# A change to a kernel

A Trainium2 kernel in raw Bass. Each change is traced through the code before it is run; then its result is given, and at the end why.

## The inputs

From the reference program:

~~~python
kernel_name = 'mk_vit_tower_d1_tok_img256_r4_248e32'
~~~

The reference program's inputs, by name, type and shape:

~~~text
x: float32 [32, 64, 64, 64]
L0_tok_ln_q_w: float32 [64]
L0_tok_ln_q_b: float32 [64]
L0_tok_Wq: float32 [64, 64]
L0_tok_ln_kv_w: float32 [64]
L0_tok_ln_kv_b: float32 [64]
L0_tok_Wkv: float32 [128, 64]
L0_tok_proj_w: float32 [64, 64]
L0_tok_proj_b: float32 [64]
L0_attn_Wx: float32 [64, 128]
L0_attn_bx: float32 [128]
L0_attn_Wbc: float32 [64, 256]
L0_attn_bbc: float32 [256]
L0_attn_Wd: float32 [64, 128]
L0_attn_bd: float32 [128]
L0_attn_Wy: float32 [128, 64]
L0_attn_by: float32 [64]
L0_ffn_w1s: float32 [255, 64]
L0_ffn_b1s: float32 [255]
L0_ffn_w2s: float32 [255, 64, 64]
L0_ffn_b2s: float32 [255, 64]
~~~

## The kernel

This version passes the check below. Parts that the changes do not touch are left out, as marked.

~~~python
import numpy as np
import concourse.bass as bass
from concourse import mybir
from contextlib import ExitStack
F32 = mybir.dt.float32
F32R = mybir.dt.float32r
ALU = mybir.AluOpType
ACT = mybir.ActivationFunctionType
AX = mybir.AxisListType
P = 128
B, C, HW = 32, 64, 64
S = 4
TH = HW // S
TOK = TH * TH
NP = S * S
HEADS = 8
HD = C // HEADS
PIX = HW * HW
TILES = B // 2
CH = 512
NCH = PIX // CH
ORDER = [0, 4, 2, 6, 1, 5, 3, 7]
EPS = 1e-5
NX = 3
# ... lines 25 to 27 left out
def front(nc, ctx, banks, x):
    f = {}
    for slot, parts in ((1, (("w_p", (4, N_ST), F32), ("w_d", (2, N_ST), F32), ("w_y", (C,), F32), ("b_p", (5,), F32), ("top_d", (1,), F32), ("top", (1,), F32),
                             ("eps", (1,), F32), ("part_above", (2,), F32), ("xn2", (2, TOK), F32), ("mag", (2 * TOK,), F32), ("decay", (2, 2 * TOK), F32),
# ... lines 32 to 37 left out
        for name, shape, dt in parts:
            n = int(np.prod(shape))
# ... lines 40 to 49 left out
    f["proj"] = banks.enter_context(nc.psum_tensor("s_proj", [P, 2, CH], F32))
    for n in ("delta", "ln2"):
        f["bank_" + n] = banks.enter_context(nc.psum_tensor("s_" + n, [P, CH], F32))
    for n in ("zeroed loaded negated parts mask centred2 squared2 var2 ln2 rstd2 norm2 proj_bx proj_c proj_d "
# ... lines 54 to 57 left out
def half(b):
    return slice(C * b, C * b + C)
def tokenizer(nc, ctx, A, h1, avg, cen, x, f):
    def sb(name, shape, dt=F32):
        return ctx.enter_context(nc.sbuf_tensor(name, shape, dt))
    def bank(name):
        return ctx.enter_context(nc.psum_tensor(name, [P, CH], F32))
    def sem(name):
        return ctx.enter_context(nc.semaphore(name))
    x_v = A["x"].rearrange("(t b) c h w -> t (b c) (h w)", b=2)
# ... lines 68 to 71 left out
    half_px = sb("half_px", [P, TH, 2, HW])
    quarter_px = sb("quarter_px", [P, TH, HW])
    pre1 = sb("pre1", [P, 1024])
    pre2 = sb("pre2", [P, TH, HW])
# ... lines 76 to 80 left out
    mx = sb("mx", [P, 2 * TH])
    sm = sb("sm", [P, 2 * TH])
    rc = sb("rc", [P, 2 * TH])
    q4 = sb("q4", [P, 2, TH, HW])
    rs2 = sb("rs2", [P, 2 * TOK])
    rq = sb("rq", [P, TOK])
    qs = sb("qs", [P, TOK])
    w_ld = sb("w_ld", [P, 4, P])
    w_sc = sb("w_sc", [P, 3, P])
    w_kv = sb("w_kv", [P, 2, P])
    w_out = sb("w_out", [P, P])
    gq = sb("gq", [P, P])
    vec = sb("vec", [P, 8])
# ... lines 94 to 97 left out
    eps = sb("eps", [P, 1])
    b_k = [f["proj"][:, i, :] for i in range(2)]
    b_v = [f["bank_delta"], f["bank_ln2"]]
    b_a = ctx.enter_context(nc.psum_tensor("b_a", [P, 2, CH], F32))
    b_s, b_x = bank("b_s"), bank("b_x")
    x_in = [sem(f"x_in{i}") for i in range(NX)]
    names = (
        "px_halved px_quartered pooled pooled_squared pooled_biased q_moments q_mean_sq q_var q_ln q_rstd q_product "
        "q_scaled q_ready squared moments square_sums kv_mean_sq kv_var kv_clamped kv_ln kv_rstd kv_product v_copied "
# ... lines 107 to 128 stand in the diff
    @block.gpsimd
    def _(pool):
        g = nc.gpsimd
        n = [0]
        def step(ins):
            ins.then_inc(masks, 1)
            n[0] += 1
            pool.wait_ge(masks, n[0])
        def band(view, fill_outside, lo_base, lo_pat, lo_mul, hi_base, hi_pat, hi_mul):
# ... lines 138 to 141 left out
        step(g.memset(avg[:, :], 1.0 / C))
        for m in range(2):
            v = avg[:, C * m:C * m + C]
            band(v, 0.0, -C * m, [[0, C]], 1, C * m + C - 1, [[0, C]], -1)
# ... lines 146 to 148 left out
        step(g.tensor_tensor(cen[:, :], cen[:, :], avg[:, :], ALU.subtract))
# ... lines 150 to 153 left out
            band(v, 0.0, 0, [[-HD, 16]], 1, HD - 1, [[HD, 16]], -1)
        step(g.memset(msel[:, :, :], 0.0))
        for e in range(2):
            for b in range(2):
                v = msel[:, e, 16 * e + 8 * b:16 * e + 8 * b + 8]
                step(g.memset(v, 1.0 / C))
                band(v, 0.0, -C * b, [[0, 8]], 1, C * b + C - 1, [[0, 8]], -1)
        step(g.memset(e_sw[:, :, :], 1.0))
        for b in range(2):
# ... lines 163 to 199 stand in the diff
        return x[s, t % NX, CH * j:CH * j + CH]
    LO, HI = slice(0, C), slice(C, P)
    SPLIT, FIRST, SECOND = 2, slice(0, CH // 2), slice(CH // 2, CH)
    def spread_bank(t, i):
        return f["proj"] if t == TILES - 1 and i % 2 else b_a
    def slot_free(eng, tile):
        eng.wait_ge(done["kv_product"], NCH * (tile + 1))
        eng.wait_ge(done["moments"], tile + 1)
        eng.wait_ge(done["squared"], 4 * (tile + 1))
# ... lines 209 to 212 left out
    def _(sp):
        for t in range(NX, TILES):
            sp.wait_ge(done["kv_product"], NCH * (t - NX + 1))
            sp.wait_ge(done["moments"], t - NX + 1)
            sp.wait_ge(done["squared"], 4 * (t - NX + 1))
            sp.wait_ge(done["pooled"], t - NX + 1)
            sp.dma_start(x[:, t % NX, :], x_v[t, :, :]).then_inc(x_in[t % NX], 16)
        loaded = f["is_loaded"]
        slot_free(sp, TILES - 3)
        w = A["scan_weights"].rearrange("c (k n) -> c k n", k=4)
        for b in range(2):
            sp.dma_start(f["w_p"][half(b), :, :], w).then_inc(loaded, 16)
        sp.dma_start(f["b_p"][:, 0:4], A["scan_biases"]).then_inc(loaded, 16)
        for b in range(2):
            sp.dma_start(f["b_p"][half(b), 4:5], A["L0_attn_by"].rearrange("(c o) -> c o", o=1)).then_inc(loaded, 16)
        sp.dma_start(f["w_y"][:, :], A["L0_attn_Wy"]).then_inc(loaded, 16)
        sp.wait_ge(f["is_zeroed"], ZEROED)
        slot_free(sp, TILES - 2)
        for b in range(2):
            sp.dma_start(f["w_d"][half(b), b, :], w[:, 3, :]).then_inc(loaded, 16)
        for b in range(2):
            sp.dma_start(f["b1"][C * b:C * b + 3, 0:NODES], A["b1r"].broadcast_to([3, NODES])).then_inc(loaded, 16)
            sp.dma_start(f["w1"][half(b), 0:NODES], A["w1T"]).then_inc(loaded, 16)
    @block.scalar
    def _(act):
        a = nc.scalar
        def square(t, part):
            if not live(t):
# ... lines 241 to 246 stand in the diff
                         ACT.Square).then_inc(done["squared"], 1)
        def pool_square(t):
            if not live(t):
                return
            act.wait_ge(done["pooled"], t + 1)
            if t > 0:
                act.wait_ge(done["q_moments"], t)
            a.activation(rs2[:, TOK:2 * TOK], rs2[:, 0:TOK], ACT.Square, scale=NP ** -0.5).then_inc(done["pooled_squared"], 1)
        def pool_bias(t):
# ... lines 256 to 261 stand in the diff
                return
            act.wait_ge(done["q_moments"], t + 1)
            if t > 0:
                act.wait_ge(done["q_scaled"], t)
            a.activation(rq[:, :], b_x[:, 0:TOK], ACT.Square).then_inc(done["q_mean_sq"], 1)
        def q_ln(t):
            if not live(t):
                return
            act.wait_ge(done["q_var"], t + 1)
            a.activation(rq[:, :], rq[:, :], ACT.Ln, bias=eps[:, :]).then_inc(done["q_ln"], 1)
        def q_rstd(t):
            if not live(t):
                return
            act.wait_ge(done["q_ln"], t + 1)
            a.activation(rq[:, :], rq[:, :], ACT.Exp, scale=-0.5).then_inc(done["q_rstd"], 1)
        def q_final(t):
            if not live(t):
# ... lines 279 to 285 stand in the diff
                         qs[:, :].rearrange("p (n s) -> p n s", s=1).broadcast_to([P, TOK, S]),
                         ACT.Identity, bias=vec[:, 5:6]).then_inc(done["q_ready"], 1)
        def kv_mean(t):
            if not live(t):
                return
            act.wait_ge(done["moments"], t + 1)
            if t > 0:
                act.wait_ge(done["kv_var"], t)
# ... lines 294 to 299 left out
        def kv_ln(t):
# ... lines 301 to 303 left out
            a.activation(rkv[:, :], rkv[:, :], ACT.Ln, bias=eps[:, :]).then_inc(done["kv_ln"], 1)
        def kv_rstd(t):
# ... lines 306 to 308 left out
            a.activation(rkv[:, :], rkv[:, :], ACT.Exp, scale=-0.5).then_inc(done["kv_rstd"], 1)
        def copy_v(t, n):
            if not live(t):
                return
            act.wait_ge(done["kv_product"], NCH * t + n + 1)
            if t > 1:
                act.wait_ge(done["va_ready"], 4 * (t - 2) + n // 2 + 1)
            a.activation(v_sb[:, t % 2, n, :], b_v[n % 2][:, :], ACT.Copy).then_inc(done["v_copied"], 1)
        def softmax_exp(t):
            if not live(t):
# ... lines 319 to 332 stand in the diff
            kv_rstd(t - 2)
            copy_v(t - 2, 7)
            q_rstd(t - 1)
            copy_v(t - 1, 0)
            q_final(t - 1)
            square(t - 1, 2)
            softmax_exp(t - 2)
            copy_v(t - 1, 1)
# ... lines 341 to 353 left out
        mag, sq2, r2, b_p, eps2 = (f[n] for n in "mag sq2 r2 b_p eps".split())
# ... lines 355 to 360 left out
        a.activation(r2[:, :], r2[:, :], ACT.Exp, scale=-0.5).then_inc(f["is_rstd2"], 1)
        act.wait_ge(f["is_negated"], 1)
        act.wait_ge(f["is_proj_d"], 1)
        a.activation(mag[:, :], b_d[:, :], ACT.Relu, scale=-1.0, bias=f["top_d"][:, :]).then_inc(f["is_below_top"], 1)
        act.wait_ge(f["is_below_top"], 1)
        a.activation(mag[:, :], mag[:, :], ACT.Exp, scale=-1.0, bias=f["top"][:, :]).then_inc(f["is_exp_delta"], 1)
# ... lines 367 to 369 left out
        a.activation(f["decay"][:, 0, :], mag[:, :], ACT.Exp, scale=-1.0).then_inc(f["is_decayed"], 1)
# ... lines 371 to 373 left out
        a.activation(f["om"][:, 0, :], f["decay"][:, 0, :], ACT.Identity, scale=-1.0, bias=1.0).then_inc(f["is_one_minus"], 1)
# ... lines 375 to 378 left out
        a.activation(r2[:, :], r2[:, :], ACT.Exp, scale=-0.5).then_inc(f["is_rstd2"], 1)
# ... lines 380 to 382 left out
    def _(pool):
        g = nc.gpsimd
        H2 = TH // 2
        def halve(t, h):
            if not 0 < t < TILES:
                return
            pool.wait_ge(x_in[t % NX], 16 * (t // NX + 1))
            v = x[:, t % NX, :].rearrange("p (h s w) -> p h s w", s=S, w=HW)
            s = slice(H2 * h, H2 * h + H2)
            if t > 1:
                pool.wait_ge(done["px_quartered"], 2 * (t - 2) + h + 1)
            g.tensor_tensor(half_px[:, s, :, :], v[:, s, 0:2, :], v[:, s, 2:4, :], ALU.add).then_inc(done["px_halved"], 1)
        def quarter(t, h):
            if not 0 < t < TILES:
                return
            s = slice(H2 * h, H2 * h + H2)
            pool.wait_ge(done["px_halved"], 2 * t + h - 1)
            if t > 1:
                pool.wait_ge(done["pooled"], t)
            g.tensor_tensor(quarter_px[:, s, :], half_px[:, s, 0, :], half_px[:, s, 1, :], ALU.add).then_inc(done["px_quartered"], 1)
        def fold_rows(t, e):
# ... lines 404 to 406 left out
            v = va[:, 4 * e:4 * e + 4, :].rearrange("p j (h s w) -> p (j h) s w", s=S, w=HW)
# ... lines 408 to 410 left out
            g.tensor_tensor(p1, v[:, :, 0:2, :], v[:, :, 2:4, :], ALU.add).then_inc(done["halved"], 1)
        def fold_row(t, e):
# ... lines 413 to 419 left out
            g.tensor_tensor(dst, p1[:, :, :, 0, :], p1[:, :, :, 1, :], ALU.add).then_inc(done["quartered"], 1)
        def fold_pairs(t):
# ... lines 422 to 424 left out
            if t > 0:
                pool.wait_ge(done["folded"], t)
            p2 = pre2[:, :, :].rearrange("p h (w u) -> p (h w) u", u=S)
            g.tensor_tensor(pre3[:, :, :], p2[:, :, 0:2], p2[:, :, 2:4], ALU.add).then_inc(done["paired"], 1)
        def fold_last(t):
# ... lines 430 to 434 left out
            g.tensor_tensor(pre4[:, :], pre3[:, :, 0], pre3[:, :, 1], ALU.add).then_inc(done["folded"], 1)
        def part_masks():
# ... lines 437 to 440 left out
            for b in range(2):
                for k in range(2):
                    pool.wait_ge(mask, n)
                    g.affine_select(out=above[:, k:2], in_=above[:, k:2], compare_op=ALU.not_equal, fill=0.0, base=-C * b - k, pattern=[[0, 2 - k]], channel_multiplier=1).then_inc(mask, 1)
# ... lines 445 to 459 left out
    def _(v):
# ... lines 461 to 463 left out
        def pool_last(t):
# ... lines 465 to 470 left out
            d.tensor_reduce(rs2[:, 0:TOK], quarter_px[:, :, :].rearrange("p h (w u) -> p (h w) u", u=S), AX.X, ALU.add).then_inc(done["pooled"], 1)
        def qk_mul(t, n):
# ... lines 473 to 480 left out
            d.tensor_tensor(qk[:, slot(n), :].rearrange("p (h s w) -> p h s w", s=S, w=HW),
                            b_k[n % 2][:, :].rearrange("p (h s w) -> p h s w", s=S, w=HW),
                            q4[:, t % 2, 2 * j:2 * j + 2, :].rearrange("p h (o w) -> p h o w", o=1).broadcast_to([P, 2, S, HW]),
                            ALU.mult).then_inc(done["qk_ready"], 1)
        def va_mul(t, i):
# ... lines 486 to 494 left out
            d.tensor_tensor(va[:, at:at + 3:2, :], spread_bank(t, i)[:, :, :], v_sb[:, t % 2, n:n + 2, :], ALU.mult).then_inc(done["va_ready"], 1)
# ... lines 496 to 503 left out
        hs = lambda a, h: a[:, 256 * h:256 * h + 256].rearrange("p (s w u) -> p s w u", s=S, u=S)
        hb = lambda a, h: a[:, TH * h:TH * h + TH].rearrange("p (a w u) -> p a w u", a=1, u=1).broadcast_to([P, S, TH, S])
        def scale_scores(t):
# ... lines 507 to 510 left out
            d.tensor_tensor(b_s[:, :], b_s[:, :], rkv[:, :], ALU.mult).then_inc(done["scores_scaled"], 1)
        def scores_max(t):
# ... lines 513 to 515 left out
            d.tensor_reduce(mx[:, :].rearrange("p (h w) -> p h w", w=TH),
                            b_s[:, :].rearrange("p (h s w u) -> p h w s u", h=2, s=S, u=S), AX.XY, ALU.max).then_inc(done["scores_max"], 1)
        def shift_scores(t):
# ... lines 519 to 521 left out
            for h in range(2):
                d.tensor_tensor(hs(b_s, h), hs(b_s, h), hb(mx, h), ALU.subtract).then_inc(done["scores_shifted"], 1)
        def sum_exps(t):
# ... lines 525 to 527 left out
            d.tensor_reduce(sm[:, :].rearrange("p (h w) -> p h w", w=TH),
                            b_s[:, :].rearrange("p (h s w u) -> p h w s u", h=2, s=S, u=S), AX.XY, ALU.add).then_inc(done["exp_sum"], 1)
        def scale_exps(t):
# ... lines 531 to 533 left out
            d.tensor_tensor(b_s[:, :], b_s[:, :], rkv[:, :], ALU.mult).then_inc(done["exps_scaled"], 1)
# ... lines 535 to 539 left out
        def weigh(t):
# ... lines 541 to 546 left out
            for h in range(2):
                d.tensor_tensor(hs(a_sb, h), hs(b_s, h), hb(rc, h), ALU.mult).then_inc(done["weights"], 1)
        def q_var(t):
# ... lines 550 to 552 left out
            d.scalar_tensor_tensor(rq[:, :], rq[:, :], -1.0, b_x[:, TOK:2 * TOK], ALU.mult, ALU.add).then_inc(done["q_var"], 1)
        def q_scale(t):
# ... lines 555 to 560 left out
            d.tensor_tensor(qs[:, :], b_x[:, 0:TOK], rq[:, :], ALU.mult).then_inc(done["q_scaled"], 1)
        def finish(t):
# ... lines 563 to 567 left out
            d.tensor_tensor(dst, b_x[:, 0:TOK], dst, ALU.add).then_inc(done["h1_ready"], 1)
        def zero_front():
            zeroed = f["is_zeroed"]
            slot_free(v, TILES - 2)
            d.memset(f["w_d"][:, :, :], 0.0).then_inc(zeroed, 1)
            d.memset(f["b1"][:, :], 0.0).then_inc(zeroed, 1)
            d.memset(f["eps"][:, :], EPS).then_inc(zeroed, 1)
            d.memset(f["top"][:, :], DELTA_TOP).then_inc(zeroed, 1)
            d.memset(f["w1"][:, NODES:256], 0.0).then_inc(zeroed, 1)
        def delta_limit():
            v.wait_ge(f["is_loaded"], FRONT_LOADS)
            d.tensor_scalar(f["top_d"][:, :], f["b_p"][:, 3:4], -1.0, DELTA_TOP, ALU.mult, ALU.add).then_inc(f["is_negated"], 1)
        def bias_parts():
# ... lines 581 to 584 left out
            d.scalar_tensor_tensor(rest[:, :], part[:, 0, :], above[:, 0:1], b1[:, :], ALU.mult, ALU.add).then_inc(parts, 1)
# ... lines 586 to 588 left out
            d.scalar_tensor_tensor(rest[:, :], part[:, 1, :], above[:, 1:2], rest[:, :], ALU.mult, ALU.add).then_inc(parts, 1)
            v.wait_ge(parts, 4)
            d.tensor_copy(total[:, :], rest[:, :]).then_inc(parts, 1)
        def normalise_first(i):
            v.wait_ge(f["is_rstd2"], i + 1)
            d.tensor_tensor(f["xn2"][:, i, :], b_l2[:, 0:TOK], f["r2"][:, :], ALU.mult).then_inc(f["is_norm2"], 1)
        def scan_first():
# ... lines 596 to 598 left out
            d.scalar_tensor_tensor(two(om[:, 0, :]), b_p2[:, :, 0:TOK], b_p[:, 1:2], two(om[:, 0, :]), ALU.add, ALU.mult).then_inc(f["is_gated"], 1)
            v.wait_ge(f["is_gated"], 1)
            d.scalar_tensor_tensor(two(drive[:, :]), b_p2[:, :, TOK:2 * TOK], b_p[:, 0:1], two(om[:, 0, :]), ALU.add, ALU.mult).then_inc(f["is_driven"], 1)
            v.wait_ge(f["is_driven"], 1)
            v.wait_ge(f["is_decayed"], 1)
            for b in range(2):
                s = slice(TOK * b, TOK * b + TOK)
                d.tensor_tensor_scan(states[:, s], decay[:, 0, s], drive[:, s], 0.0, ALU.mult, ALU.add).then_inc(f["is_scanned"], 1)
            v.wait_ge(f["is_scanned"], 2)
            v.wait_ge(f["is_proj_c"], 1)
            d.scalar_tensor_tensor(two(y[:, :]), b_p2[:, :, 0:TOK], b_p[:, 2:3], two(states[:, :]), ALU.add, ALU.mult).then_inc(f["is_gated_y"], 1)
# ... lines 610 to 643 left out
                normalise_first(1)
                scan_first()
    @block.tensor
    def _(pe):
        mm = nc.tensor.matmul
        def kv(t, n):
            if not live(t):
                return
            j, i = ORDER[n], n % 2
# ... lines 653 to 660 stand in the diff
                pe.wait_ge(done["v_copied"], m - 1)
            mm(b_k[i][LO, :], w_kv[LO, 0, LO], px(t, j, LO), start=True, stop=True)
            if n == SPLIT:
                values(t, n, SECOND)
            else:
                mm(b_v[i][HI, :], w_kv[LO, 1, LO], px(t, j, LO), start=True, stop=True)
                mm(b_v[i][LO, :], w_kv[HI, 1, HI], px(t, j, HI), start=True, stop=True)
            mm(b_k[i][HI, :], w_kv[HI, 0, HI], px(t, j, HI), start=True, stop=True).then_inc(done["kv_product"], 1)
        def values(t, n, cols):
            j, i = ORDER[n], n % 2
            mm(b_v[i][HI, cols], w_kv[LO, 1, LO], px(t, j, LO)[:, cols], start=True, stop=True)
            mm(b_v[i][LO, cols], w_kv[HI, 1, HI], px(t, j, HI)[:, cols], start=True, stop=True)
# ... lines 673 to 678 left out
        def spread(t, i):
# ... lines 680 to 684 left out
            if m == 0:
                pe.wait_ge(masks, MASKS)
# ... lines 687 to 690 left out
            else:
                pe.wait_ge(done["va_ready"], m - 1)
            to = spread_bank(t, i)
            lo, hi = ORDER[2 * i], ORDER[2 * i + 1]
            mm(to[LO, 0, :], e_sw[LO, lo, LO], a_sb[LO, :], start=True, stop=True)
            mm(to[HI, 0, :], e_sw[LO, lo, HI], a_sb[LO, :], start=True, stop=True)
            mm(to[LO, 1, :], e_sw[HI, hi, LO], a_sb[HI, :], start=True, stop=True)
            mm(to[HI, 1, :], e_sw[HI, hi, HI], a_sb[HI, :], start=True, stop=True).then_inc(done["a_spread"], 1)
        def scores(t, e):
# ... lines 700 to 705 stand in the diff
                i = mm(b_s[32 * c:32 * c + 32, :], sel[:, e, :], qk[:, 4 * e + c, :], start=e == 0, stop=e == 1)
            i.then_inc(done["scores"], 1)
        def mean(t):
            if not live(t):
                return
            pe.wait_ge(done["q_scaled"], t + 1)
            if t == 0:
                pe.wait_ge(masks, SELECTED)
# ... lines 714 to 722 left out
            if t > 2:
                pe.wait_ge(done["h1_ready"], t - 2)
            for e in range(2):
                for c in range(4):
                    i = mm(b_x[32 * c:32 * c + 32, :], msel[:, e, :], x_sq[:, 2 * c + e, :], start=e == 0, stop=e == 1)
            i.then_inc(done["square_sums"], 1)
        def q_moments(t):
            if not live(t):
# ... lines 731 to 737 stand in the diff
            mm(b_x[HI, :], avg_px[HI, HI], rs2[HI, :], start=True, stop=True).then_inc(done["q_moments"], 1)
        def q_mm(t):
            if not live(t):
                return
            pe.wait_ge(done["q_var"], t + 1)
            mm(b_x[LO, 0:TOK], gq[LO, LO], rs2[LO, 0:TOK], start=True, stop=True)
            mm(b_x[HI, 0:TOK], gq[HI, HI], rs2[HI, 0:TOK], start=True, stop=True).then_inc(done["q_product"], 1)
        def out_mm(t):
# ... lines 746 to 751 stand in the diff
                pe.wait_ge(done["kv_var"], TILES)
                pe.wait_ge(done["h1_ready"], t)
            mm(b_x[LO, 0:TOK], w_out[HI, LO], pre4[HI, :], start=True, stop=True)
            mm(b_x[HI, 0:TOK], w_out[LO, HI], pre4[LO, :], start=True, stop=True).then_inc(done["attn_out"], 1)
        def centre_first(i):
            if i > 0:
                pe.wait_ge(f["is_norm2"], i)
            else:
# ... lines 760 to 762 left out
        def variance_first(i):
            pe.wait_ge(f["is_squared2"], i + 1)
            mm(b_l2[:, TOK:2 * TOK], avg[:, :], f["sq2"][:, :], start=True, stop=True).then_inc(f["is_var2"], 1)
# ... lines 766 to 786 left out
        for t in range(TILES + 4):
            kv(t - 1, 1)
            values_ahead(t - 1)
            mean(t - 1)
            kv(t - 1, 2)
# ... lines 792 to 795 left out
            kv(t - 1, 3)
# ... lines 797 to 804 left out
                delta_first(1)
                outputs_first()
                variance_first(2)
            kv(t - 1, 4)
            square_sum(t - 1)
            scores(t - 1, 0)
            kv(t - 1, 5)
            if t == TILES + 1:
# ... lines 813 to 827 stand in the diff
I32 = mybir.dt.int32
U32 = mybir.dt.uint32
NODES = 255
LEVELS = 8
NT = TILES * 4
ROW = 144
UNITS = 12
GRP = 32
# ... lines 836 to 847 left out
def scan_and_route(nc, ctx, banks, A, h1, avg, cen, f, wt, gid, row0, ident, rows_d):
    def sb(name, shape, dt=F32):
        return ctx.enter_context(nc.sbuf_tensor("r_" + name, shape, dt))
    def sem(name):
        return ctx.enter_context(nc.semaphore("r_" + name))
    w_p, w_d, w_y, b_p, top_d, top, w1, b1_sum, eps = (f[n] for n in "w_p w_d w_y b_p top_d top w1 b1_sum eps".split())
# ... lines 854 to 874 left out
    def bank(name, n=1):
        return banks.enter_context(nc.psum_tensor("s_" + name, [P, n, CH], F32))
    b_p2, b_d, b_l2, b_g = f["proj"], f["bank_delta"], f["bank_ln2"], bank("logits", 2)
    b_l3, b_t = (bank(n)[:, 0, :] for n in ("ln3", "turn"))
    consts, filled, table, wt_ready = (sem(n) for n in "consts filled table wt_ready".split())
# ... lines 880 to 883 left out
    centred3, squared3, var3, ln3, rstd3, norm3 = (sem(n + "3") for n in "centred squared var ln rstd norm".split())
    y_out, h2_ready = sem("y_out"), sem("h2_ready")
    h_rows, h_kept, x_rows, x_kept, logits, logits_kept = (sem(n) for n in "h_rows h_kept x_rows x_kept logits logits_kept".split())
    chosen, magnitudes, grouped, hot_ready, ranked, ranks_used, rank_hot, slotted, slots_ready, weights, steps, tables_ready = (sem(n) for n in
        "chosen magnitudes grouped hot_ready ranked ranks_used rank_hot slotted slots_ready weights steps tables_ready".split())
    table_part, table_sum = sem("table_part"), sem("table_sum")
    COUNTED, FLOORED, LEADS, ENDED = (1, 5), (2, 6), 7, (4, 10)
    COLUMN, SUMMED, ROWS_READY = (1, 4), (2, 5), (3, 6)
    scattered = [sem(f"scattered{q}") for q in range(2)]
    block = ctx.enter_context(nc.Block(no_gpsimd_drain=True))
    CONST_LN, CONST_ROUTE, CONST_ALL, CONST_TABLE = 2, 9, 13, 21
    COUNT, ENDS, LEAD = (slice(448 + i, 449 + i) for i in range(3))
# ... lines 896 to 899 left out
    def _(sp):
        n = 0
        def ld(dst, src):
            nonlocal n
            sp.dma_start(dst, src).then_inc(table, 16)
            n += 16
        sp.wait_ge(consts, CONST_ALL)
        spare = rows_d[SPARE * BLK:SPARE * BLK + BLK, :]
        sp.dma_start(spare, fill[:, :]).then_inc(filled, 16)
        sp.wait_ge(filled, 16)
        heads = rows_d[0:SPARE * BLK, :].rearrange("(g r) c -> g (r c)", g=GRP)
        pads = spare[0:BLK - 1, :].rearrange("(o r) c -> o (r c)", o=1)
        sp.dma_start(heads[:, 0:(BLK - 1) * ROW], pads.broadcast_to([GRP, (BLK - 1) * ROW])).then_inc(filled, 16)
        w2 = A["w2T"]
        for l in range(6):
# ... lines 915 to 920 left out
            for v in range(cn):
                ld(wt[half(side), v * r:(v + 1) * r, k + 1, :], w2[:, n0 + v:n0 + v + 1, :].broadcast_to([C, r, C]))
# ... lines 923 to 926 left out
        b2 = A["L0_ffn_b2s"]
        for first, slot in ((PATH0, BIAS_EVEN), (PATH0 + UNITS, BIAS_ODD)):
            for l in range(6):
# ... lines 930 to 932 left out
                ld(wt[q:q + 1, :, slot, :].rearrange("q (v r) o -> q v r o", r=r),
                   b2[n0:n0 + cn, :].rearrange("(q v r) o -> q v r o", q=1, r=1).broadcast_to([1, cn, r, C]))
# ... lines 935 to 939 left out
        sp.wait_ge(filled, 32)
        table_loads[0] = n
    @block.gpsimd
    def _(pool):
# ... lines 944 to 977 left out
        def path_weights(c):
# ... lines 979 to 986 left out
            done(g.tensor_tensor(u(1), pw[:, q, :, 0], bits[:, q, 5, :], ALU.mult))
            done(g.tensor_tensor(right[:, :], pw[:, q, :, 1], bits[:, q, 5, :], ALU.mult))
# ... lines 989 to 991 left out
            done(g.tensor_tensor(u(5), right[:, :], bits[:, q, 6, :], ALU.mult))
            pool.wait_ge(weights, m[0])
            done(g.tensor_tensor(u(4), right[:, :], u(5), ALU.subtract))
            done(g.tensor_tensor(u(3), left[:, :], bits[:, q, 6, :], ALU.mult))
# ... lines 996 to 1027 left out
    def _(act):
# ... lines 1029 to 1037 left out
        def log_var2(c, k):
# ... lines 1039 to 1044 left out
            a.activation(r2[:, :], b_l2[:, TOK:2 * TOK], ACT.Ln, bias=eps[:, :]).then_inc(ln2, 1)
        def recip_std2(c, k):
# ... lines 1047 to 1049 left out
            a.activation(r2[:, :], r2[:, :], ACT.Exp, scale=-0.5).then_inc(rstd2, 1)
        def delta_kept(c, k):
# ... lines 1052 to 1057 left out
            a.activation(mag[:, :], b_d[:, :], ACT.Relu, scale=-1.0, bias=top_d[:, :]).then_inc(below_top, 1)
        def delta_exp(c, k):
# ... lines 1060 to 1062 left out
            a.activation(mag[:, :], mag[:, :], ACT.Exp, scale=-1.0, bias=top[:, :]).then_inc(exp_delta, 1)
# ... lines 1064 to 1068 left out
        def decay_exp(c, k):
# ... lines 1070 to 1075 left out
            a.activation(decay[:, i % 2, :], mag[:, :], ACT.Exp, scale=-1.0).then_inc(decayed, 1)
        def complement(c, k):
# ... lines 1078 to 1083 left out
            a.activation(om[:, i % 2, :], decay[:, i % 2, :], ACT.Identity, scale=-1.0, bias=1.0).then_inc(one_minus, 1)
        def residual(c, k):
# ... lines 1086 to 1092 left out
            a.activation(h2[:, i % 2, :], b_p2[:, 0, TOK:2 * TOK], ACT.Identity, bias=b_p[:, 4:5]).then_inc(h2_ready, 1)
# ... lines 1094 to 1101 left out
        def log_var3(c, k):
# ... lines 1103 to 1108 left out
            a.activation(r3[:, :], b_l3[:, TOK:2 * TOK], ACT.Ln, bias=eps[:, :]).then_inc(ln3, 1)
        def recip_std3(c, k):
# ... lines 1111 to 1113 left out
            a.activation(r3[:, :], r3[:, :], ACT.Exp, scale=-0.5).then_inc(rstd3, 1)
        def turned_rows(c, k, at):
            return pay[:, c % 2, 4 * k:4 * k + 4, at:at + C].rearrange("p (b f) c -> p f b c", b=2)
        def keep_h(c, k):
# ... lines 1118 to 1122 left out
            a.activation(turned_rows(c, k, H0), b_t[:, 0:TOK].rearrange("p (f b c) -> p f b c", f=2, b=2), ACT.Copy).then_inc(h_kept, 1)
        def keep_x(c, k):
# ... lines 1125 to 1129 left out
            a.activation(turned_rows(c, k, X0), b_t[:, 0:TOK].rearrange("p (f b c) -> p f b c", f=2, b=2), ACT.Copy).then_inc(x_kept, 1)
        def keep_logits(c, k, b):
# ... lines 1132 to 1137 left out
            a.activation(lg[:, c % 2, n:n + 2, :], b_g[:, b, :].rearrange("p (f n) -> p f n", f=2), ACT.Copy).then_inc(logits_kept, 1)
# ... lines 1139 to 1185 left out
    def _(v):
        d = nc.vector
        two = lambda a: a.rearrange("p (b t) -> p b t", b=2)
        def normalise2(c, k):
# ... lines 1190 to 1196 left out
            d.tensor_tensor(xn2[:, i % 2, :], b_l2[:, 0:TOK], r2[:, :], ALU.mult).then_inc(norm2, 1)
        def gate(c, k):
# ... lines 1199 to 1203 left out
            d.scalar_tensor_tensor(two(om[:, i % 2, :]), b_p2[:, :, 0:TOK], b_p[:, 1:2], two(om[:, i % 2, :]), ALU.add, ALU.mult).then_inc(gated, 1)
        def drive_in(c, k):
# ... lines 1206 to 1209 left out
            d.scalar_tensor_tensor(two(drive[:, :]), b_p2[:, :, TOK:2 * TOK], b_p[:, 0:1], two(om[:, i % 2, :]), ALU.add, ALU.mult).then_inc(driven, 1)
        def scan(c, k):
# ... lines 1212 to 1216 left out
            for b in range(2):
                s = slice(TOK * b, TOK * b + TOK)
                d.tensor_tensor_scan(states[:, s], decay[:, i % 2, s], drive[:, s], 0.0, ALU.mult, ALU.add).then_inc(scanned, 1)
        def gate_y(c, k):
# ... lines 1221 to 1227 left out
            d.scalar_tensor_tensor(two(y[:, :]), b_p2[:, :, 0:TOK], b_p[:, 2:3], two(states[:, :]), ALU.add, ALU.mult).then_inc(gated_y, 1)
        def normalise3(c, k):
# ... lines 1230 to 1236 left out
            d.tensor_tensor(xn3[:, i % 2, :], b_l3[:, 0:TOK], r3[:, :], ALU.mult).then_inc(norm3, 1)
        def level(c, l):
            q, s = c % 2, 2 ** (LEVELS - 1 - l) - 1
            if l < 5:
                d.tensor_scalar(bits[:, q, l, :], lg[:, q, :, l], 0.0, float(2 ** (4 - l)), ALU.is_gt, ALU.mult).then_inc(chosen, 1)
# ... lines 1242 to 1259 left out
        def one_hot(c):
# ... lines 1261 to 1263 left out
            d.tensor_reduce(grp[:, :], bits[:, q, 0:5, :].rearrange("p l n -> p n l"), AX.X, ALU.add).then_inc(grouped, 1)
# ... lines 1265 to 1271 left out
        def slots(c):
# ... lines 1273 to 1276 left out
            d.tensor_tensor(rank[:, :, :], b_t[:, 0:QC * GRP].rearrange("p (n g) -> p n g", g=GRP),
                            base[:, q, :].rearrange("p (o g) -> p o g", o=1).broadcast_to([P, QC, GRP]), ALU.add).then_inc(ranks_used, 1)
            d.tensor_tensor(base[:, 1 - q, :], b_t[:, QC * GRP:(QC + 1) * GRP], base[:, q, :], ALU.add).then_inc(ranks_used, 1)
            v.wait_ge(ranks_used, 2 * c + 2)
            d.tensor_tensor(rank[:, :, :], rank[:, :, :], hot[:, 0:QC, :], ALU.mult).then_inc(rank_hot, 1)
# ... lines 1282 to 1284 left out
            d.tensor_reduce(slot[:, :], rank[:, :, :], AX.X, ALU.add).then_inc(slotted, 1)
# ... lines 1286 to 1294 left out
        def floor_early():
            v.wait_ge(table_sum, COLUMN[0])
            step(d.tensor_scalar(count_i[:, :], b_d[0:GRP, COUNT], 0.0, None, ALU.add))
            step(d.tensor_scalar(count_i[:, :], count_i[:, :], BLK.bit_length() - 1, None, ALU.logical_shift_right))
            d.tensor_copy(full[:, :], count_i[:, :]).then_inc(table_part, 1)
        def ends_early():
            v.wait_ge(table_part, FLOORED[0])
            d.tensor_scalar(free_blocks[:, :], full[:, :], -1.0, float(REG), ALU.mult, ALU.add).then_inc(table_part, 1)
# ... lines 1303 to 1306 left out
            step(d.tensor_scalar(used[:, :], used[:, :], float(EARLY), 0.0, ALU.add, ALU.max))
            step(d.tensor_tensor(used[:, :], used[:, :], full[:, :], ALU.min))
        def table_early():
            v.wait_ge(table_sum, ROWS_READY[0])
            d.tensor_copy(gid[0:1, 0:EARLY], b_d[0:1, 288:288 + EARLY]).then_inc(tables_ready, 1)
            d.scalar_tensor_tensor(row0[0:1, 0:EARLY], b_d[0:1, 320:320 + EARLY], float(BLK), row_at[:, :], ALU.mult, ALU.add).then_inc(tables_ready, 1)
        def floor_late():
            v.wait_ge(table_sum, COLUMN[1])
            step(d.scalar_tensor_tensor(rest[:, :], used[:, :], -float(BLK), b_t[0:GRP, COUNT], ALU.mult, ALU.add))
            step(d.tensor_scalar(count_i[:, :], rest[:, :], float(BLK - 1), None, ALU.add))
# ... lines 1317 to 1319 left out
            step(d.scalar_tensor_tensor(lead[:, :], blocks[:, :], -float(BLK), b_t[0:GRP, COUNT], ALU.mult, ALU.add))
            d.tensor_scalar(lead[:, :], lead[:, :], float(BLK - 1), None, ALU.add).then_inc(table_part, 1)
        def ends_late():
            v.wait_ge(table_sum, ROWS_READY[0])
            d.tensor_scalar(free_blocks[:, :], blocks[:, :], -1.0, float(REG), ALU.mult, ALU.add).then_inc(table_part, 1)
# ... lines 1325 to 1328 left out
        def table_late():
# ... lines 1330 to 1332 left out
            step(d.tensor_tensor(at_block[:, :], b_t[0:1, LATE:2 * LATE], block_no[0:1, :], ALU.add))
            step(d.tensor_scalar(at_block[:, :], at_block[:, :], float(SPARE), None, ALU.min))
            d.scalar_tensor_tensor(row0[0:1, EARLY:NBLK], at_block[:, :], float(BLK), lead_row[:, :], ALU.mult, ALU.add).then_inc(tables_ready, 1)
# ... lines 1336 to 1367 left out
    def _(pe):
        mm = nc.tensor.matmul
# ... lines 1370 to 1376 left out
        def spread2(c, k):
# ... lines 1378 to 1380 left out
            mm(b_l2[:, TOK:2 * TOK], avg[:, :], sq2[:, :], start=True, stop=True).then_inc(var2, 1)
# ... lines 1382 to 1451 left out
        def spread3(c, k):
# ... lines 1453 to 1455 left out
            mm(b_l3[:, TOK:2 * TOK], avg[:, :], sq3[:, :], start=True, stop=True).then_inc(var3, 1)
# ... lines 1457 to 1546 left out
def mix_blocks(nc, ctx, block, routed, wt, gid, row0, ident, rows_d, out_d):
    def sb(name, shape, dt=F32):
        return ctx.enter_context(nc.sbuf_tensor(name, shape, dt))
    def sem(name):
        return ctx.enter_context(nc.semaphore(name))
# ... lines 1552 to 1555 left out
    xs = sb("m_xs", [P, RING, UNITS, C])
    xsT = sb("m_xsT", [P, RING, KT, P])
    w_cur = sb("m_w_cur", [P, RING, KT + 1, C])
# ... lines 1559 to 1561 left out
    orow = sb("orow", [P, ROWS, C])
# ... lines 1563 to 1566 left out
    PATHS = slice(PATH0, PATH0 + 2 * UNITS)
    def path_bank(m):
        return rb if isinstance(m, int) and m < 2 else pb
    scaled, turned_a, turned_b, turned_p, kept_a, kept_b, kept_p, w_kept, mixed, mixed_kept, back, back_kept, weighed = (sem("m_" + n) for n in
        "scaled turned_a turned_b turned_p kept_a kept_b kept_p w_kept mixed mixed_kept back back_kept weighed".split())
    rows_in = [sem(f"m_rows_in{i}") for i in range(ROWS)]
    written = [sem(f"m_written{i}") for i in range(ROWS)]
# ... lines 1574 to 1588 left out
    def _(sp):
        def load(k, i):
            b = ROWS * k + i
            if due(b - ROWS + 1):
                sp.wait_ge(scaled, b - ROWS + 1)
                sp.wait_ge(written[i], 16 * k)
            r = sp.value_load(row0[0:1, b:b + 1] if isinstance(b, int) else row0[0:1, bass.ds(b, 1)], min_val=0, max_val=SPARE * BLK)
            sp.dma_start(rows[:, i, :], rows_d[bass.ds(r, BLK), :]).then_inc(rows_in[i], 16)
        sp.wait_ge(tables_ready, 2)
        for q in range(2):
            sp.wait_ge(scattered[q], 16 * QC * EARLY_CHUNKS // 2)
        for i in range(ROWS):
            load(0, i)
        sp.wait_ge(tables_ready, 4)
        for q in range(2):
            sp.wait_ge(scattered[q], 8 * NT)
        with sp.Fori(1, TURNS) as k:
# ... lines 1606 to 1608 left out
    def _(v):
        d = nc.vector
        d.memset(biasT[:, :, :], 0.0).then_inc(kept_p, 1)
        def step(k, j):
            m = TURN * k + j
            for h in range(2):
                if there(m):
# ... lines 1616 to 1620 left out
                    d.tensor_tensor(xs[:, i % RING, :, :], rows[:, i, X0:X0 + C].rearrange("p (o c) -> p o c", o=1).broadcast_to([P, UNITS, C]),
                                    path_w[:, j, PATH0 + UNITS * h:PATH0 + UNITS * h + UNITS].rearrange("p (u o) -> p u o", o=1).broadcast_to([P, UNITS, C]), ALU.mult).then_inc(scaled, 1)
# ... lines 1623 to 1628 left out
            if there(m - 3):
# ... lines 1630 to 1635 left out
                d.tensor_tensor(orow[:, i:i + 2, :], rb[:, 0:P].rearrange("p (b c) -> p b c", b=2), rows[:, i:i + 2, H0:H0 + C], ALU.add).then_inc(back_kept, 1)
# ... lines 1637 to 1654 left out
    def _(act):
# ... lines 1656 to 1659 left out
        def step(k, j):
# ... lines 1661 to 1673 left out
            for h in range(2):
                if there(m):
# ... lines 1676 to 1679 left out
                    a.activation(w_cur[:, i % RING, :, :], wt[:, bass.ds(g, 1), h:h + KT + 1, :].rearrange("p o k c -> p (o k) c"), ACT.Copy).then_inc(w_kept, 1)
                    act.wait_ge(turned_a, b + 1)
                    kept = a.activation(xsT[:, i % RING, 0:4, :], turned[h][0][:, :].rearrange("p (u n) -> p u n", u=4), ACT.Copy)
                    if h and by_scalar(m):
                        act.wait_ge(turned_b, b + 1)
                        kept = a.activation(xsT[:, i % RING, 4:KT, :], turned[h][1][:, 0:2 * P].rearrange("p (u n) -> p u n", u=2), ACT.Copy)
                    kept.then_inc(kept_a, 1)
            if there(m):
# ... lines 1688 to 1692 left out
                a.activation(biasT[PATHS, j % 2, :], path_bank(m)[PATHS, 0:P], ACT.Copy).then_inc(kept_p, 1)
        steps_of(act, step, 2, 1)
    @block.tensor
    def _(pe):
        mm = nc.tensor.matmul
        def step(k, j):
# ... lines 1699 to 1706 left out
            for h in range(2):
                if there(m):
                    b, i = 2 * m + h, 2 * j + h
                    pe.wait_ge(scaled, b + 1)
# ... lines 1711 to 1727 left out
            if there(m - 1):
# ... lines 1729 to 1735 left out
                for u in range(KT + 1):
                    for h in range(2):
                        data = biasT[:, (j + 1) % 2, :] if u == KT * h else xsT[:, i + h, u - 1 + h, :]
                        t = mm(ob[(j + 1) % 2][C * h:C * h + C, 0:P], w_cur[:, i + h, u, :], data, start=u == 0, stop=u == KT)
# ... lines 1740 to 1763 left out
def program(nc, A, out):
    rows_d = nc.dram_tensor("rows_by_group", ((SPARE + 1) * BLK, ROW), F32, kind="Internal").ap()
    with ExitStack() as top:
        h1, avg, cen = (top.enter_context(nc.sbuf_tensor(n, [P, w], F32)) for n, w in (("h1", TILES * TOK), ("avg", P), ("cen", P)))
        x = top.enter_context(nc.sbuf_tensor("x_px", [P, NX, PIX], F32))
        banks = ExitStack()
        f = front(nc, top, banks, x)
        with ExitStack() as ctx:
            tokenizer(nc, ctx, A, h1, avg, cen, x, f)
        wt = top.enter_context(nc.sbuf_tensor("wt", [P, GRP, KT + 2, C], F32))
        gid, row0 = (top.enter_context(nc.sbuf_tensor(n, [1, P], I32)) for n in ("gid", "row0"))
        ident = top.enter_context(nc.sbuf_tensor("ident", [P, P], F32))
        with ExitStack() as ctx:
            block, routed = scan_and_route(nc, ctx, banks, A, h1, avg, cen, f, wt, gid, row0, ident, rows_d)
# ... lines 1778 to 1784 left out
def kernel(**inputs):
# ... lines 1786 to 1789 left out
    arrays["tok_weights"] = np.ascontiguousarray(np.concatenate([np.asarray(inputs["L0_tok_" + n]) for n in ("Wq", "Wkv", "proj_w")]).T)
    arrays["tok_vectors"] = np.ascontiguousarray(np.stack([np.asarray(inputs["L0_tok_" + n]) for n in ("ln_q_w", "ln_q_b", "ln_kv_w", "ln_kv_b", "proj_b")], axis=1))
# ... lines 1792 to 1797 left out
    A = {n: nc.dram_tensor("in_" + n, a.shape, mybir.dt.from_np(a.dtype), kind="ExternalInput").ap() for n, a in arrays.items()}
    out = nc.dram_tensor("out", (TOKENS, C), F32, kind="ExternalOutput").ap()
    program(nc, A, out)
    r = run_bass_kernel_spmd(nc, [{"in_" + n: a for n, a in arrays.items()}], core_ids=[0])
    return r.results[0]["out"].reshape(B, TOK, C)
~~~

## The check

Each version is built for the chip and then run in the instruction-level simulator with its race detector on. The run must end, and the outputs must be finite and agree with the reference within bounds. A version can fail by a data race, a semaphore race, a deadlock, NaN or inf, wrong values, a read of memory that it has not written, or a refusal by the build. The simulator fills memory that was never written with NaN and refuses most reads of bytes that still belong to an earlier tile.

## Change 1, to the kernel above

~~~diff
--- before.py
+++ after.py
@@ -107,22 +107,24 @@
         "qk_ready scores scores_scaled scores_max scores_shifted exps exp_sum exp_recip exps_scaled weights "
         "a_spread va_ready halved quartered paired folded attn_out h1_ready")
     done = {n: sem(n) for n in names.split()}
-    LOADS, CENTRED, SELECTED, MASKS, FOLDED = 16 * 6, 8, 28, 33, 7
-    zeroed, loaded, masks, scaled, prod, folded, x_top, top_pooled = (sem(n) for n in
-        ("w_zeroed", "w_loaded", "w_masks", "w_scaled", "w_prod", "w_folded", "x_top", "top_pooled"))
-    TOP = PIX // 2
+    LOADS, AVERAGED, CENTRED, SELECTED, MASKS = 16 * 4, 5, 8, 28, 33
+    ZERO, AVERAGE, PARTS, FOLDED = 3, 4, 7, 8
+    SCALED, KV_COPIED, COPIED = 3, 6, 8
+    loaded, masks, prod, folded, copied = (sem(n) for n in ("w_loaded", "w_masks", "w_prod", "w_folded", "w_copied"))
+    x_part = [sem(f"x_part{i}") for i in range(3)]
+    PART = PIX // 4
+    RUNS_UP = 14
     block = ctx.enter_context(nc.Block(no_gpsimd_drain=True))
     @block.sync
     def _(sp):
-        for b in range(2):
-            sp.dma_start(vec[C * b:C * b + C, 0:5], A["tok_vectors"]).then_inc(loaded, 16)
-        sp.wait_ge(zeroed, 3)
+        w = A["tok_weights"].rearrange("c (k d) -> c k d", k=4)
         for b in range(2):
             s = slice(C * b, C * b + C)
-            o = slice(C * (1 - b), C * (1 - b) + C)
-            w = A["tok_weights"].rearrange("c (k d) -> c k d", k=4)
             sp.dma_start(w_ld[s, :, s], w).then_inc(loaded, 16)
-            sp.dma_start(w_out[o, s], w[:, 3, :]).then_inc(loaded, 16)
+            sp.dma_start(vec[s, 0:5], A["tok_vectors"]).then_inc(loaded, 16)
+        sp.wait_ge(x_part[0], 16)
+        for b in range(2):
+            sp.dma_start(w_out[C * (1 - b):C * (1 - b) + C, C * b:C * b + C], w[:, 3, :]).then_inc(x_part[0], 16)
         sp.wait_ge(x_in[0], 16)
         for t in range(1, NX):
             sp.dma_start(x[:, t, :], x_v[t, :, :]).then_inc(x_in[t], 16)
@@ -163,37 +165,35 @@
             band(e_sw[:, :, C * b:C * b + C], 0.0, C * (1 - b), [[16 * HD, NCH], [1, C]], -HD, HD - 1 - C * (1 - b), [[-16 * HD, NCH], [-1, C]], HD)
     @block.vector
     def _(v):
-        nc.vector.memset(w_ld[:, :, :], 0.0).then_inc(zeroed, 1)
-        nc.vector.memset(w_out[:, :], 0.0).then_inc(zeroed, 1)
-        nc.vector.memset(eps[:, :], EPS).then_inc(zeroed, 1)
-        def pool_half(h):
-            nc.vector.tensor_reduce(rs2[:, 128 * h:128 * h + 128].rearrange("p (h w) -> p h w", w=TH),
-                                    x[:, 0, TOP * h:TOP * h + TOP].rearrange("p (h s w u) -> p h w s u", s=S, w=TH, u=S),
-                                    AX.XY, ALU.add).then_inc(done["pooled"] if h else top_pooled, 1)
+        nc.vector.memset(w_ld[0:C, :, C:P], 0.0).then_inc(folded, 1)
+        nc.vector.memset(w_ld[C:P, :, 0:C], 0.0).then_inc(folded, 1)
+        nc.vector.memset(eps[:, :], EPS).then_inc(folded, 1)
+        def pool_part(i):
+            nc.vector.tensor_reduce(rs2[:, 64 * i:64 * i + 64].rearrange("p (h w) -> p h w", w=TH),
+                                    x[:, 0, PART * i:PART * i + PART].rearrange("p (h s w u) -> p h w s u", s=S, w=TH, u=S),
+                                    AX.XY, ALU.add).then_inc(done["pooled"] if i == 3 else folded, 1)
         v.wait_ge(masks, CENTRED)
         nc.vector.tensor_scalar(avg_px[:, :], avg[:, :], 1.0 / NP, None, ALU.mult).then_inc(folded, 1)
-        v.wait_ge(x_top, 16)
-        pool_half(0)
+        for i in range(3):
+            v.wait_ge(x_part[i], 16)
+            pool_part(i)
         v.wait_ge(x_in[0], 16)
-        v.wait_ge(top_pooled, 1)
-        pool_half(1)
+        v.wait_ge(folded, PARTS)
+        pool_part(3)
         v.wait_ge(loaded, LOADS)
-        v.wait_ge(prod, 1)
-        for i in range(2):
-            nc.vector.tensor_copy(w_kv[:, i, :], b_k[0][:, P * (i + 1):P * (i + 2)]).then_inc(folded, 1)
-        nc.vector.tensor_scalar(gq[:, :], b_k[0][:, 0:P], C ** -0.5 / NP, None, ALU.mult).then_inc(folded, 1)
-        nc.vector.tensor_scalar(vec[:, 5:6], b_k[1][:, 0:1], C ** -0.5, None, ALU.mult).then_inc(folded, 1)
-        nc.vector.tensor_copy(vec[:, 6:7], b_k[1][:, 1:2]).then_inc(folded, 1)
         v.wait_ge(prod, 2)
-        nc.vector.tensor_tensor(vec[:, 7:8], b_v[0][:, 0:1], vec[:, 4:5], ALU.add).then_inc(folded, 1)
+        nc.vector.tensor_tensor(vec[:, 7:8], b_s[:, 2:3], vec[:, 4:5], ALU.add).then_inc(folded, 1)
     @block.tensor
     def _(pe):
-        pe.wait_ge(scaled, 3)
+        pe.wait_ge(masks, AVERAGED)
+        for i in range(RUNS_UP):
+            nc.tensor.matmul(b_a[:, 0, 0:P], avg[:, :], avg[:, :], start=True, stop=True)
+        pe.wait_ge(copied, SCALED)
         pe.wait_ge(masks, CENTRED)
         for i in range(3):
             nc.tensor.matmul(b_k[0][:, P * i:P * (i + 1)], cen[:, :], w_sc[:, i, :], start=True, stop=True)
-        nc.tensor.matmul(b_k[1][:, 0:1], w_ld[:, 0, :], vec[:, 1:2], start=True, stop=True)
-        nc.tensor.matmul(b_k[1][:, 1:2], w_ld[:, 2, :], vec[:, 3:4], start=True, stop=True).then_inc(prod, 1)
+        nc.tensor.matmul(b_s[:, 0:1], w_ld[:, 0, :], vec[:, 1:2], start=True, stop=True)
+        nc.tensor.matmul(b_s[:, 1:2], w_ld[:, 2, :], vec[:, 3:4], start=True, stop=True).then_inc(prod, 1)
     def live(t):
         return 0 <= t < TILES
     def px(t, j, s=slice(0, P)):
@@ -241,6 +241,9 @@
                 return
             if part == 0:
                 act.wait_ge(x_in[t % NX], 16 * (t // NX + 1))
+                if t == 0:
+                    for part_in in x_part:
+                        act.wait_ge(part_in, 16)
                 if t > 0:
                     act.wait_ge(done["square_sums"], t)
             a.activation(x_sq[:, 2 * part:2 * part + 2, :], x[:, t % NX, 1024 * part:1024 * part + 1024].rearrange("p (j n) -> p j n", n=CH),
@@ -256,6 +259,8 @@
             if not live(t):
                 return
             act.wait_ge(done["pooled"], t + 1)
+            if t == 0:
+                act.wait_ge(folded, FOLDED)
             a.activation(h1[:, TOK * t:TOK * t + TOK], rs2[:, 0:TOK], ACT.Identity, scale=1.0 / NP, bias=vec[:, 7:8]).then_inc(done["pooled_biased"], 1)
         def q_mean(t):
             if not live(t):
@@ -279,7 +284,7 @@
                 return
             act.wait_ge(done["q_scaled"], t + 1)
             if t == 0:
-                act.wait_ge(folded, FOLDED)
+                act.wait_ge(copied, COPIED)
             if t > 1:
                 act.wait_ge(done["qk_ready"], NCH * (t - 1))
             a.activation(q4[:, t % 2, :, :].rearrange("p h (w s) -> p (h w) s", s=S),
@@ -319,14 +324,19 @@
                 return
             act.wait_ge(done["scores_shifted"], 2 * t + 2)
             a.activation(b_s[:, :], b_s[:, :], ACT.Exp).then_inc(done["exps"], 1)
-        act.dma_start(x[:, 0, 0:TOP], x_v[0, :, 0:TOP]).then_inc(x_top, 16)
-        act.dma_start(x[:, 0, TOP:PIX], x_v[0, :, TOP:PIX]).then_inc(x_in[0], 16)
+        for i in range(4):
+            act.dma_start(x[:, 0, PART * i:PART * i + PART], x_v[0, :, PART * i:PART * i + PART]).then_inc(x_in[0] if i == 3 else x_part[i], 16)
         act.preload_act_table_set("natural_log_exp_and_others")
         act.wait_ge(loaded, LOADS)
+        act.wait_ge(folded, ZERO)
         for i, w in ((0, 0), (1, 2), (2, 2)):
-            a.activation(w_sc[:, i, :], w_ld[:, i, :], ACT.Identity, scale=vec[:, w:w + 1]).then_inc(scaled, 1)
-        act.wait_ge(x_top, 16)
-        act.wait_ge(zeroed, 3)
+            a.activation(w_sc[:, i, :], w_ld[:, i, :], ACT.Identity, scale=vec[:, w:w + 1]).then_inc(copied, 1)
+        act.wait_ge(prod, 1)
+        for i in range(2):
+            a.activation(w_kv[:, i, :], b_k[0][:, P * (i + 1):P * (i + 2)], ACT.Copy).then_inc(copied, 1)
+        a.activation(gq[:, :], b_k[0][:, 0:P], ACT.Identity, scale=C ** -0.5 / NP).then_inc(copied, 1)
+        a.activation(vec[:, 6:7], b_s[:, 1:2], ACT.Copy).then_inc(copied, 1)
+        a.activation(vec[:, 5:6], b_s[:, 0:1], ACT.Identity, scale=C ** -0.5).then_inc(copied, 1)
         for t in range(TILES + 2):
             kv_ln(t - 2)
             q_ln(t - 1)
@@ -653,8 +663,9 @@
             if n == 0:
                 pe.wait_ge(x_in[t % NX], 16 * (t // NX + 1))
                 if t == 0:
-                    pe.wait_ge(x_top, 16)
-                    pe.wait_ge(folded, FOLDED)
+                    for part_in in x_part:
+                        pe.wait_ge(part_in, 16)
+                    pe.wait_ge(copied, KV_COPIED)
             m = NCH * t + n
             if m > 1:
                 pe.wait_ge(done["qk_ready"], m - 1)
@@ -700,6 +711,8 @@
             if not live(t):
                 return
             pe.wait_ge(done["qk_ready"], NCH * t + 4 * e + 4)
+            if t == 0:
+                pe.wait_ge(folded, FOLDED)
             if e == 0 and t > 0:
                 pe.wait_ge(done["weights"], 2 * t)
             for c in range(4):
@@ -731,7 +744,7 @@
                 return
             pe.wait_ge(done["pooled_squared"], t + 1)
             if t == 0:
-                pe.wait_ge(folded, 1)
+                pe.wait_ge(folded, AVERAGE)
             if t > 0:
                 pe.wait_ge(done["kv_var"], t)
             mm(b_x[LO, :], avg_px[LO, LO], rs2[LO, :], start=True, stop=True)
@@ -746,6 +759,8 @@
             if not live(t):
                 return
             pe.wait_ge(done["folded"], t + 1)
+            if t == 0:
+                pe.wait_ge(x_part[0], 48)
             if t + 3 < TILES:
                 pe.wait_ge(done["kv_mean_sq"], t + 4)
             else:
@@ -813,15 +828,17 @@
                 variance_first(0)
             spread(t - 2, 0)
             kv(t - 1, 6)
+            if t == 0:
+                pe.wait_ge(copied, COPIED)
+                mm(b_s[:, 2:3], w_ld[:, 3, :], vec[:, 6:7], start=True, stop=True).then_inc(prod, 1)
+                kv(0, 0)
             q_moments(t)
-            if t == 0:
-                pe.wait_ge(folded, 6)
-                mm(b_v[0][:, 0:1], w_ld[:, 3, :], vec[:, 6:7], start=True, stop=True).then_inc(prod, 1)
             kv(t - 1, 7)
             spread(t - 2, 1)
             if t == TILES + 1:
                 delta_first(0)
-            kv(t, 0)
+            if t > 0:
+                kv(t, 0)
             scores(t - 1, 1)
             q_mm(t)
             spread(t - 2, 2)
~~~

### Trace

1. Hunks in order.
   - Setup: new constants. `zeroed`, `scaled`, `x_top` and `top_pooled` go; `copied` and `x_part[0..2]` come. SP loads the diagonal `w_ld` blocks with no wait, then `vec`, and `w_out` after `x_part[0]`.
   - Vector preamble: three memsets, `avg_px`, four `pool_part`, one add into `vec[:, 7:8]`, all counted mostly on `folded`.
   - PE preamble: 14 matmuls into `b_a`; weight products into `b_k[0]`, vector products into `b_s`.
   - `square`, `pool_bias`, `q_final`: changed waits.
   - ACT preamble: four x DMAs, scaling, then evacuation of `b_k[0]` and `b_s`.
   - `kv`, `scores`, `q_moments`, `out_mm`: first-tile waits.
   - PE loop: the third product goes to `b_s[:, 2:3]`; `kv(0, 0)` moves ahead of `q_moments(0)`.

2. Semaphore budget and names. Eight preamble semaphores are replaced by five plus three `x_part`, again eight. No SBUF or PSUM tensor is added. Printed uses of the old names are all replaced; `zeroed` in `zero_front` is its own `f["is_zeroed"]`.

3. `w_ld` loads against memsets. DMA writes `w_ld[s, :, s]`, rows 0-63 columns 0-63 and rows 64-127 columns 64-127. The memsets write `[0:C, :, C:P]` and `[C:P, :, 0:C]`. Bytes are disjoint and together cover all 128 x 4 x 128. `loaded` receives two `w_ld` and two `vec` DMAs: 4 x 16 = 64 = `LOADS`. ACT waits `loaded` 64 and `folded` 3 before reading `w_ld`, and 3 is exactly the three memsets, `eps` included. The DMA part of the Trainium skill says only the full count means landed; 64 is the full count.

4. `w_out` without zero fill. DMAs write rows 64-127 columns 0-63 (b=0) and rows 0-63 columns 64-127 (b=1). `out_mm` reads `w_out[HI, LO]` and `w_out[LO, HI]`, precisely those blocks, so unwritten diagonals are never read. Does the first read wait? `pe.wait_ge(x_part[0], 48)` at t = 0: 16 from the x part and 32 from these DMAs.

5. Can `x_part[0] >= 16` be met by the wrong increments, as two queues feed it? SP issues the `w_out` DMAs only after its own `sp.wait_ge(x_part[0], 16)`, so the first 16 are always the x part. Readers waiting at 16 see the right event, and 48 needs everything. No semaphore race here.

6. Count on `folded`: memsets 1-3, `avg_px` 4 = `AVERAGE`, parts 0-2 give 5, 6, 7 = `PARTS`, the final add 8 = `FOLDED`. All are VectorE instructions, and the PSUM page calls that queue strict FIFO. `pool_part(3)` increments `pooled` after `v.wait_ge(folded, PARTS)`, so `pooled` = 1 covers all of `rs2[:, 0:256]`. Shapes: PART = 1024 = 16 rows of 64, h = 4, output 4 x 16 = 64; slices 0, 64, 128, 192 match. Each part waits for its DMA, the last on `x_in[0]` 16.

7. Warm-up matmuls. `AVERAGED` = 5: one memset plus two `band` calls. Is a band two steps? The e_sw section has a memset plus two bands, and MASKS − SELECTED = 33 − 28 = 5, so yes. All 128 x 128 of `avg` is then written and final; the printed step after only reads it, and lines 146 to 148 are left out but CENTRED − 5 = 3 leaves two steps beside the subtract, which fits building `cen`. The `b_a` result is never read before `spread` overwrites it with `start=True` on the same engine, whose matmuls complete in program order. Nothing opens there.

8. `copied` count: `w_sc` 1-3 = `SCALED`, `w_kv` 4-5, `gq` 6 = `KV_COPIED`, `vec[:, 6:7]` 7, `vec[:, 5:6]` 8 = `COPIED`. ACT waits `prod` 1, carried by the last PE matmul, so the earlier `b_k[0]` matmuls are complete too. `b_s` columns 0 and 1 both use `start=True`; the second clears bits, not data, and column 0 is a finished single matmul, so its value survives. Copy and Identity with an immediate or pointer scale are ordinary ScalarE forms, writing fp32 SBUF.

9. Bank conflicts in `b_k[0]`: `kv(0, 0)` overwrites it. It waits `copied` 6, after both `w_kv` copies and `gq`; those are the only readers left, since VectorE no longer touches it. `b_k[1]`, `b_v[0]` and `b_v[1]` now have no preamble use at all.

10. Bank conflicts in `b_s`: PE writes column 2 after `pe.wait_ge(copied, COPIED)`, when both ACT reads are complete. VectorE reads column 2 after `prod` 2. `scores(0, 0)` then overwrites the bank: it waits `qk_ready` 4 and `folded` 8, after that add. No pair remains unordered.

11. Deadlock over the new order? ACT preamble needs `loaded`, `folded` 3, and `prod` 1; PE's `prod` 1 needs `copied` 3 and masks only. PE at t = 0 waits `copied` 8, reached before ACT's loop, then issues the product (`prod` 2). VectorE waits for `prod` 2 and then reaches `folded` 8. `pool_bias(0)` waits for that on ACT, and PE's product waits on nothing in the ACT loop. `kv(0, 0)` needs only x and `copied`. `q_moments(0)` needs `pooled_squared`; `pool_square(0)` needs `pooled`, which precedes VectorE's `prod` wait. Calls in the PE loop before these have t − 1 or less, not live. The chain ends.

12. Does moving `kv(0, 0)` lose an ordering? m = 0 takes no `qk_ready` wait. For t > 0 the call stays where it was, so each tile gets eight products: at t = 1, `kv(0, 1)` to `kv(0, 7)` precede `kv(1, 0)`. `NCH * t + n` counts still hold.

13. Other readers of x slot 0: `square(0, 0)` on ACT waits the three parts as well as `x_in[0]`, and `kv(0, 0)` does the same on PE. GpSimd skips t = 0. SP reloads slot 0 only after `kv_product` 8, `moments` 1, `squared` 4, `pooled` 1.

14. Folded weights downstream: `q_mm(0)` reads `gq` after PE passed `copied` 8. `q_final(0)` reads `vec[:, 5:6]` after `copied` 8, `pool_bias(0)` reads `vec[:, 7:8]` after `folded` 8, and `eps` is behind `folded` 3 on ACT. Values are the old formulas: scale C^-0.5/NP for `gq`, C^-0.5 for column 5.

15. Weighing. No fault was followed to a failure. The riskiest new access is the reuse of `b_s` by three engines; `pe.wait_ge(copied, COPIED)` with the `folded` wait in `scores` closes it. The second is dropping the `w_out` fill, closed by the blocks read in `out_mm`. The remaining doubt lies in left-out lines; the forecast is that the version passes.

Verdict before the run: it passes the check (chance of passing: 89 in 100).

### Result

The version passed the check. It also gave the right result on a Trainium2 chip.

## Why change 1 passed

A near version failed with a data race:

~~~text
PsumBankConflict: PSUM bank conflict (core 0): PE WRITE(b_s) and the earlier Activation READ(b_s) both use PSUM bank 6, partitions 0-31, and nothing orders them: the earlier instruction is Activation instruction #12 and engine PE is only synchronized with Activation instructions through #11.
Prior Instruction I-279 : ACT Activation out=[dt.float32@vec_set+5:[[8, 128], [1, 1]]] in=[dt.float32@b_s_set:[[512, 128], [1, 1]], 0, 0.125, 0] func=ActivationFunctionType.Identity  update:S[w_copied]++1
[cut]
~~~

From that version to this one (the hunks that bear on the fault; 7 others are left out):

~~~diff
--- before.py
+++ after.py
@@ -108,7 +108,8 @@
         "a_spread va_ready halved quartered paired folded attn_out h1_ready")
     done = {n: sem(n) for n in names.split()}
-    LOADS, AVERAGED, CENTRED, SELECTED, MASKS, FOLDED, COPIED = 16 * 4, 5, 8, 28, 33, 2, 5
-    zeroed, loaded, out_loaded, masks, scaled, prod, folded, copied, top_pooled = (sem(n) for n in
-        ("w_zeroed", "w_loaded", "w_out_loaded", "w_masks", "w_scaled", "w_prod", "w_folded", "w_copied", "top_pooled"))
+    LOADS, AVERAGED, CENTRED, SELECTED, MASKS = 16 * 4, 5, 8, 28, 33
+    ZERO, AVERAGE, PARTS, FOLDED = 3, 4, 7, 8
+    SCALED, KV_COPIED, COPIED = 3, 6, 8
+    loaded, masks, prod, folded, copied = (sem(n) for n in ("w_loaded", "w_masks", "w_prod", "w_folded", "w_copied"))
     x_part = [sem(f"x_part{i}") for i in range(3)]
     PART = PIX // 4
@@ -327,7 +329,7 @@
         act.preload_act_table_set("natural_log_exp_and_others")
         act.wait_ge(loaded, LOADS)
-        act.wait_ge(zeroed, 3)
+        act.wait_ge(folded, ZERO)
         for i, w in ((0, 0), (1, 2), (2, 2)):
-            a.activation(w_sc[:, i, :], w_ld[:, i, :], ACT.Identity, scale=vec[:, w:w + 1]).then_inc(scaled, 1)
+            a.activation(w_sc[:, i, :], w_ld[:, i, :], ACT.Identity, scale=vec[:, w:w + 1]).then_inc(copied, 1)
         act.wait_ge(prod, 1)
         for i in range(2):
@@ -828,5 +830,5 @@
             kv(t - 1, 6)
             if t == 0:
-                pe.wait_ge(copied, 4)
+                pe.wait_ge(copied, COPIED)
                 mm(b_s[:, 2:3], w_ld[:, 3, :], vec[:, 6:7], start=True, stop=True).then_inc(prod, 1)
                 kv(0, 0)
~~~

The likeliest break is the bank `b_s`. ScalarE reads columns 0 and 1 out of it, then the tensor engine writes column 2 into it. The line that keeps this right is `pe.wait_ge(copied, COPIED)` before `mm(b_s[:, 2:3], ...)`.

`copied` counts three `w_sc` scalings, two `w_kv` copies, `gq`, `vec[:, 6:7]` and last `vec[:, 5:6]`: 3 + 2 + 1 + 1 + 1 = 8 = `COPIED`. At 8 both reads of `b_s` are complete.

The near version counted the scalings on `scaled`, so `copied` reached only 5, and it waited `pe.wait_ge(copied, 4)`. That covers the copy to `vec[:, 6:7]`, the matmul's operand, but not the Identity that reads `b_s[:, 0:1]` into `vec[:, 5:6]`. The message names exactly that read, `out=[dt.float32@vec_set+5`, as Activation instruction #12, with PE synchronized only through #11.

The rule comes from the message and the Trainium skill's PSUM page: two engines in one bank and quadrant need an order even at different columns. The read in the message covers column 0 and the write column 2, so a check by address would see no overlap. VectorE's later read of column 2 is closed by `prod` 2, and `scores` by `folded` 8.

The trace in hindsight. The forecast was right. Step 10 decided it, resting on step 8's count of 3 + 2 + 1 + 1 + 1 = 8: the wait covers both ScalarE reads of `b_s`, the one the near version left out included. Step 15 also named this bank as the riskiest access. Recounted and agreeing: `loaded` 4 x 16 = 64, `x_part[0]` 16 + 32 = 48, `folded` 3 + 1 + 3 + 1 = 8, `masks` 1 + 2 x 2 = 5 for `AVERAGED`. Step 7 inferred the building of `cen` partly from left-out lines, and step 11's chain passes helpers that are partly left out. The result settles both doubts for this run, as well as the narrowed `w_ld` fill and the dropped `w_out` fill.

To carry over. When PSUM evacuation moves to another engine and a later matmul reuses the bank, check that its wait counts every earlier read of that bank, not only the one that produces the matmul's operand. Different columns do not excuse a missing wait.
